# A change to a kernel

A Trainium2 kernel in Tile for eight cores. Each change is traced through the code before it is run; then its result is given, and at the end why.

## The inputs

From the reference program:

~~~python
kernel_name = 'mk_decoder_preln_d1_seqx_r4_fae1e5'
~~~

The reference program's inputs, by name, type and shape, before any split over the cores:

~~~text
x: bfloat16 [2, 1024, 256]
ctx_768: bfloat16 [2, 154, 192]
L0_attn_Wq: bfloat16 [256, 256]
L0_attn_bq: bfloat16 [256]
L0_attn_Wk: bfloat16 [256, 256]
L0_attn_bk: bfloat16 [256]
L0_attn_Wv: bfloat16 [256, 256]
L0_attn_bv: bfloat16 [256]
L0_attn_Wo: bfloat16 [256, 256]
L0_attn_bo: bfloat16 [256]
L0_xattn_w_q: bfloat16 [256, 1024]
L0_xattn_w_k: bfloat16 [192, 1024]
L0_xattn_w_v: bfloat16 [192, 1024]
L0_xattn_w_o: bfloat16 [1024, 256]
L0_xattn_b_o: bfloat16 [256]
L0_ffn_w_router: bfloat16 [16, 256]
L0_ffn_gate_up_proj: bfloat16 [16, 256, 1024]
L0_ffn_down_proj: bfloat16 [16, 512, 256]
L0_ffn_w_gate: bfloat16 [512, 256]
L0_ffn_w_up: bfloat16 [512, 256]
L0_ffn_w_down: bfloat16 [256, 512]
~~~

## The kernel

This version passes the check below.

~~~python
import concourse.bass as bass
import concourse.tile as tile
from concourse import mybir
from concourse.libnrt import PhysicalAddress, logical_to_physical_core_id
from concourse.kernels.custom_comms.operand import get_peer_info
ACT = mybir.ActivationFunctionType
ALU = mybir.AluOpType
AX = mybir.AxisListType
F32, F16, BF = mybir.dt.float32, mybir.dt.float16, mybir.dt.bfloat16
C = 64
def input_shard_spec():
    return {"x": ("core_a", None, None), "ctx_768": ("core_a", None, None)}
def kernel(tc, ins, outs):
    nc = tc.nc
    from contextlib import ExitStack
    with ExitStack() as es:
        body(nc, tc, ins, outs[0], es)
def body(nc, tc, ins, out, es):
    V, S, G, T, SP = nc.vector, nc.scalar, nc.gpsimd, nc.tensor, nc.sync
    cst = es.enter_context(tc.sbuf_pool(name="cst", bufs=1))
    wk = es.enter_context(tc.sbuf_pool(name="wk", bufs=2))
    ps = es.enter_context(tc.psum_pool(name="ps", bufs=2))
    front_cm = tc.sbuf_pool(name="front", bufs=1)
    front = front_cm.__enter__()
    NE_ = 9
    n_ = [0]
    def sb(shape, dt, name):
        return cst.tile(shape, dt, name=name)
    def fr(shape, dt, name):
        return front.tile(shape, dt, name=name)
    def tmp(shape, dt, tag, bufs=2):
        n_[0] += 1
        return wk.tile(shape, dt, name=f"{tag}_{n_[0]}", tag=tag, bufs=bufs)
    def ftmp(shape, dt, tag, bufs=2):
        n_[0] += 1
        return front.tile(shape, dt, name=f"{tag}_{n_[0]}", tag=tag, bufs=bufs)
    def psS(shape=(128, 1024), dt=F32):
        n_[0] += 1
        return ps.tile(list(shape), dt, name=f"S{n_[0]}", tag="S", bufs=2)
    def psM(shape=(128, 512), dt=F32):
        n_[0] += 1
        return ps.tile(list(shape), dt, name=f"M{n_[0]}", tag="M", bufs=2)
    def psA(shape=(128, 512), dt=F32):
        n_[0] += 1
        return ps.tile(list(shape), dt, name=f"A{n_[0]}", tag="A", bufs=2)
    x = ins["x"][0]
    x_all = fr([128, 8, 256], BF, "x_all")
    xq = fr([128, 2, 256], BF, "xq")
    xqv = x.rearrange("(t p j) d -> j p t d", p=128, j=4)
    def load_x(i, n):
        SP.dma_start(out=x_all[:, i:i + n, :], in_=x[128 * i:128 * (i + n)].rearrange("(t p) d -> p t d", p=128))
    jv = S.partition_id() % 4
    load_x(0, 1)
    S.dma_start(out=xq[:, 0, :], in_=xqv[bass.ds(jv, 1), :, 0, :].rearrange("a p d -> (a p) d"))
    load_x(1, 2)
    load_x(3, 1)
    S.dma_start(out=xq[:, 1, :], in_=xqv[bass.ds(jv, 1), :, 1, :].rearrange("a p d -> (a p) d"))
    def loadw(name, rows, cols, nm, eng=None, al=None):
        k = rows // 128
        w = (al or sb)([128, k, cols], BF, nm)
        (eng or SP).dma_start(out=w[:], in_=ins[name].rearrange("(k p) n -> p k n", p=128))
        return w
    Wk_ = loadw("L0_attn_Wk", 256, 256, "Wk_", S, al=fr)
    Wq_ = loadw("L0_attn_Wq", 256, 256, "Wq_", S, al=fr)
    bq = fr([128, 2], BF, "bq")
    SP.dma_start(out=bq[:], in_=ins["L0_attn_bq"].rearrange("(t p) -> p t", p=128), allow_slow_non_contiguous=True)
    bv = fr([128, 2], BF, "bv")
    SP.dma_start(out=bv[:], in_=ins["L0_attn_bv"].rearrange("(t p) -> p t", p=128), allow_slow_non_contiguous=True)
    ctx = ins["ctx_768"][0]
    cx0 = fr([128, 192], BF, "cx0")
    cx1 = fr([128, 192], BF, "cx1")
    SP.dma_start(out=cx0[:], in_=ctx[0:128, :])
    SP.dma_start(out=cx1[0:26, :], in_=ctx[128:154, :])
    wk2 = fr([128, 2, 1024], BF, "wk2")
    wv2 = fr([128, 2, 1024], BF, "wv2")
    def load_w2(w, nm):
        SP.dma_start(out=w[:, 0, :], in_=ins[nm][0:128, :])
        SP.dma_start(out=w[0:64, 1, :], in_=ins[nm][128:192, :])
    load_w2(wk2, "L0_xattn_w_k")
    load_x(4, 2)
    load_x(6, 2)
    Wv_ = loadw("L0_attn_Wv", 256, 256, "Wv_", S, al=fr)
    load_w2(wv2, "L0_xattn_w_v")
    def ones_select(shape, dt, name, sels):
        t = sb(shape, dt, name)
        G.memset(t[:], 1.0)
        for pat, base, cm, op in sels:
            G.affine_select(out=t[:], in_=t[:], pattern=pat, compare_op=op, fill=0.0, base=base, channel_multiplier=cm)
        return t
    idh = ones_select([128, 128], F16, "idh", [([[1, 128]], 0, -1, ALU.is_equal)])
    mhalf = sb([128, 2], F32, "mhalf")
    G.memset(mhalf[:], -0.5)
    dum = sb([128, 1], F32, "dum")
    S.activation(dum[:], mhalf[:, 0:1], ACT.Exp)
    idb = ones_select([128, 128], BF, "idb", [([[1, 128]], 0, -1, ALU.is_equal)])
    hm = ones_select([128, 8, 32], F16, "hm", [([[-16, 8], [0, 32]], 0, 1, ALU.is_ge),
                                               ([[16, 8], [0, 32]], 15, -1, ALU.is_ge)])
    wide = sb([128, 33, 4], BF, "wide")
    G.memset(wide[:], 1.0)
    G.affine_select(out=wide[:], in_=wide[:], pattern=[[4, 33], [1, 4]], compare_op=ALU.is_ge, fill=0.0,
                    base=0, channel_multiplier=-1)
    for w in (wk2, wv2):
        G.memset(w[64:128, 1, :], 0.0)
    def ln_stats(xt, mv, dep=None):
        st = tmp([128, 6], F32, "st")
        i = V.bn_stats(out=st[:], in_=xt)
        if dep is not None:
            after(i, dep)
        V.bn_aggr(out=mv, in_=st[:])
    def rstd_of(var, n, tag):
        r = tmp([128, n], F32, tag + "r", 4)
        v = tmp([128, n], F32, tag + "v", 4)
        V.tensor_scalar(out=v[:], in0=var, scalar1=1e-5, scalar2=None, op0=ALU.add)
        G.tensor_tensor(out=r[:], in0=v[:], in1=mhalf[:, 0:n], op=ALU.pow)
        return r
    KZ = sb([128, 8, 2, 128], F16, "KZ")
    KRf = sb([128, 1280], F16, "KRf")
    KR = KRf[:, 0:1024].rearrange("p (g a n) -> p g a n", g=4, a=2)
    V2 = sb([128, 16, 65], F16, "V2")
    VR = sb([128, 4, 4, 65], F16, "VR")
    def prep_ctx():
        cT = fr([128, 2, 154], BF, "cT")
        G.memset(cT[64:128, 1, :], 0.0)
        pt = psS([128, 2, 256], BF)
        T.transpose(pt[:, 0, 0:128], cx0[:, 0:128], idb[:])
        T.transpose(pt[0:64, 1, 0:128], cx0[:, 128:192], idb[:])
        T.transpose(pt[:, 0, 128:154], cx1[0:26, 0:128], idb[0:26, 0:26])
        T.transpose(pt[0:64, 1, 128:154], cx1[0:26, 128:192], idb[0:26, 0:26])
        S.copy(cT[:, 0, :], pt[:, 0, 0:154])
        S.copy(cT[0:64, 1, :], pt[0:64, 1, 0:154])
        cT4 = fr([128, 2, 4, 32], BF, "cT4")
        G.memset(cT4[:], 0.0)
        for i in range(4):
            G.tensor_copy(cT4[:, :, i, 0:26], cT[:, :, 128:154])
        yield
        G.memset(KZ[:], 0.0)
        G.memset(KRf[:], 0.0)
        for g in range(4):
            pk = psS([128, 2, 256])
            for mm in range(2):
                m = 2 * g + mm
                for k in range(2):
                    mi = T.matmul(pk[:, mm, 0:154], lhsT=wk2[:, k, 128 * m:128 * m + 128], rhs=cT[:, k, :], start=k == 0, stop=k == 1)
                    after(mi, tr1)
            ks = ftmp([128, 2, 154], F16, "ks")
            S.copy(ks[:], pk[:, :, 0:154])
            for e in range(2):
                rows = slice(64 * e, 64 * e + 64)
                G.tensor_copy(KZ[rows, 2 * g:2 * g + 2, e, :], ks[rows, :, 0:128])
                b = 256 * g + 32 * e
                G.tensor_copy(KRf[rows, b:b + 384].rearrange("p (a n) -> p a n", a=2)[:, :, 0:26], ks[rows, :, 128:154])
            yield
        G.memset(VR[:], 0.0)
        G.memset(V2[:, :, 64:65], 1.0)
        for i in range(4):
            G.memset(VR[32 * i:32 * i + 26, :, i, 64:65], 1.0)
        for c in range(2):
            cs = slice(512 * c, 512 * c + 512)
            pv1 = psS([128, 512])
            for k in range(2):
                T.matmul(pv1[:], lhsT=cT[:, k, 0:128], rhs=wv2[:, k, cs], start=k == 0, stop=k == 1)
            S.copy(V2[:, 8 * c:8 * c + 8, 0:64], pv1[:].rearrange("p (h d) -> p h d", d=64))
            yield
            pv2 = psS([128, 512])
            for k in range(2):
                T.matmul(pv2[:], lhsT=cT4[:, k].rearrange("p a b -> p (a b)"), rhs=wv2[:, k, cs], start=k == 0, stop=k == 1)
            for i in range(4):
                rows = slice(32 * i, 32 * i + 32)
                S.copy(VR[rows, 2 * c:2 * c + 2, i, 0:64],
                              pv2[rows, :].rearrange("p (g i d) -> p g i d", g=2, i=4)[:, :, i, :])
            yield
    xnT = fr([128, 2, 1024], F16, "xnT")
    xqT = fr([128, 2, 256], F16, "xqT")
    KT = fr([128, 2, 1024], F16, "KT")
    QB = fr([128, 2, 8, 256], F16, "QB")
    Va = fr([128, 8, 16, 17], F16, "Va")
    bqf = sb([128, 2], F32, "bqf")
    def after(inst, dep):
        tc.add_manual_dep(inst.ins, dep.ins.name, mybir.DependencyInfo(
            mybir.DependencyClass.NoSync, mybir.DependencyReason.DATA), reason="order")
    def xt_of(i):
        return x_all[:, i, :] if i < 8 else xq[:, i - 8, :]
    def front_stats(grp, dep=None):
        m = tmp([128, 2, 2], F32, "mv", 5)
        for a, i in enumerate(grp):
            ln_stats(xt_of(i), m[:, a, :], dep)
        return m, rstd_of(m[:, :, 1], 2, "ln1")
    def front_xT(grp, mr, psf):
        m, r = mr
        for a, i in enumerate(grp):
            xn = ftmp([128, 256], F16, "xn", 4)
            last = V.tensor_scalar(out=xn[:], in0=xt_of(i), scalar1=m[:, a, 0:1], scalar2=r[:, a:a + 1],
                                   op0=ALU.subtract, op1=ALU.mult)
            pt = psf([128, 2, 128], F16)
            for k in range(2):
                lastT = T.transpose(pt[:, k, :], xn[:, 128 * k:128 * k + 128], idh[:])
            S.copy(xnT[:, :, 128 * i:128 * i + 128] if i < 8 else xqT[:, :, 128 * (i - 8):128 * (i - 7)], pt[:])
        return last, lastT
    def kproj(i, n, psf):
        pk = psf([128, 2, 128 * n])
        for t in range(2):
            for k in range(2):
                T.matmul(pk[:, t, :], lhsT=Wk_[:, k, 128 * t:128 * t + 128], rhs=xnT[:, k, 128 * i:128 * (i + n)],
                         start=k == 0, stop=k == 1)
        V.tensor_copy(KT[:, :, 128 * i:128 * (i + n)], pk[:])
    def qproj(qt, psf):
        pq = psf([128, 2, 128])
        qT = ftmp([128, 2, 128], F16, "qT")
        for t in range(2):
            for k in range(2):
                T.matmul(pq[:, t, :], lhsT=Wq_[:, k, 128 * t:128 * t + 128], rhs=xqT[:, k, 128 * qt:128 * qt + 128],
                         start=k == 0, stop=k == 1)
            S.activation(qT[:, t, :], pq[:, t, :], ACT.Identity, bias=bqf[:, t:t + 1])
        for t in range(2):
            V.tensor_tensor(out=QB[:, t, :, 128 * qt:128 * qt + 128].rearrange("p i (a b) -> p i a b", b=32),
                            in0=qT[:, t, :].rearrange("p (a b) -> p a b", b=32).unsqueeze(1).to_broadcast([128, 8, 4, 32]),
                            in1=hm[:].unsqueeze(2).to_broadcast([128, 8, 4, 32]), op=ALU.mult)
    def vproj(i, psf):
        pv_ = psf([128, 256])
        for k in range(2):
            T.matmul(pv_[:], lhsT=xnT[:, k, 128 * i:128 * i + 128], rhs=Wv_[:, k, :], start=k == 0, stop=k == 1)
        V.tensor_copy(Va[:, i, :, 0:16], pv_[:].rearrange("p (h d) -> p h d", h=16))
    m0 = front_stats((0, 1))
    m1 = front_stats((8, 2))
    V.tensor_copy(bqf[:], bq[:])
    front_xT((0, 1), m0, psM)
    ap1, tr1 = front_xT((8, 2), m1, psA)
    qproj(0, psA)
    kproj(0, 1, psA)
    m2 = front_stats((3, 9), ap1)
    cmask = sb([128, 32], BF, "cmask")
    S.copy(cmask[:], wide[:, 0:32, bass.ds(jv, 1)].rearrange("p a b -> p (a b)"))
    G.memset(Va[:, :, :, 16:17], 1.0)
    for _ in prep_ctx():
        pass
    def front_rest():
        kproj(1, 2, psM)
        yield
        vproj(0, psM)
        front_xT((3, 9), m2, psM)
        m3 = front_stats((4, 5), ap1)
        yield
        vproj(1, psM)
        kproj(3, 1, psM)
        yield
        vproj(2, psM)
        m4 = front_stats((6, 7), ap1)
        yield
        vproj(3, psM)
        yield
        qproj(1, psM)
        front_xT((4, 5), m3, psM)
        yield
        kproj(4, 2, psM)
        front_xT((6, 7), m4, psM)
        yield
        kproj(6, 2, psM)
        yield
        for i in range(4, 8):
            vproj(i, psM)
            yield
    brow = sb([128, 2, 256], BF, "brow")
    G.memset(brow[:], 0.0)
    SP.dma_start(out=brow[0:1, 0, :], in_=ins["L0_attn_bo"].rearrange("(a n) -> a n", a=1))
    SP.dma_start(out=brow[0:1, 1, :], in_=ins["L0_xattn_b_o"].rearrange("(a n) -> a n", a=1))
    Wo_ = loadw("L0_attn_Wo", 256, 256, "Wo_")
    wq2 = loadw("L0_xattn_w_q", 256, 1024, "wq2")
    wo2 = loadw("L0_xattn_w_o", 1024, 256, "wo2")
    wrn = fr([16, 256], BF, "wrn")
    SP.dma_start(out=wrn[:], in_=ins["L0_ffn_w_router"][:, :])
    wgn = loadw("L0_ffn_w_gate", 512, 256, "wgn", al=fr)
    wun = loadw("L0_ffn_w_up", 512, 256, "wun", al=fr)
    wdn = loadw("L0_ffn_w_down", 256, 512, "wdn", al=fr)
    egu, edn = {}, {}
    def load_expert(e, al):
        egu[e] = al([128, 2, 1024], BF, f"egu{e}")
        edn[e] = al([128, 4, 256], BF, f"edn{e}")
        SP.dma_start(out=egu[e][:], in_=ins["L0_ffn_gate_up_proj"][e].rearrange("(k p) n -> p k n", p=128))
        SP.dma_start(out=edn[e][:], in_=ins["L0_ffn_down_proj"][e].rearrange("(k p) n -> p k n", p=128))
    for e in range(NE_):
        load_expert(e, sb)
    Pz = {}
    for o in (32, 64, 96):
        for r in range(2):
            Pz[o, r] = fr([128, 8, 128], BF, f"Pz{o}_{r}")
            G.memset(Pz[o, r][:, :, 0:o], 0.0)
    E0 = sb([128, 128], BF, "E0")
    G.memset(E0[:], 0.0)
    G.memset(E0[0:1, :], 1.0)
    def late_consts():
        U = ones_select([128, 128], BF, "U", [([[1, 128]], -1, -1, ALU.is_ge)])
        on128 = sb([128, 128], BF, "on128")
        G.memset(on128[:], 1.0)
        iota_s = sb([128, 1024], F16, "iota_s")
        G.iota(iota_s[:], [[1, 1024]], base=0, channel_multiplier=0, allow_small_or_imprecise_dtypes=True)
        pidx = sb([128, 8], F32, "pidx")
        G.iota(pidx[:], [[128, 8]], base=0, channel_multiplier=1, allow_small_or_imprecise_dtypes=True)
        return U, on128, iota_s, pidx
    def prep_res():
        bvb = fr([128, 2, 128], BF, "bvb")
        ib = V.tensor_copy(bvb[:], bv[:].unsqueeze(2).to_broadcast([128, 2, 128]))
        after(ib, ap1)
        pb = psM([128, 256])
        for t in range(2):
            T.matmul(pb[:], lhsT=bvb[:, t, :], rhs=Wo_[:, t, :], start=t == 0, stop=False)
        T.matmul(pb[:], lhsT=E0[:], rhs=brow[:, 0, :], start=False, stop=True)
        xr = sb([128, 2, 256], F32, "xr")
        for t in range(2):
            V.tensor_add(xr[:, t, :], xq[:, t, :], pb[:])
        return xr
    def prep_ffn():
        def tr(dst, srcs):
            pt = psA([128, len(srcs), 128], BF)
            for a, s in enumerate(srcs):
                T.transpose(pt[:, a, :], s, idb[:])
            S.copy(dst, pt[:])
        wgT = sb([128, 2, 512], BF, "wgT")
        wuT = sb([128, 2, 512], BF, "wuT")
        for wT, wn in ((wgT, wgn), (wuT, wun)):
            for k in range(2):
                tr(wT[:, k, :].rearrange("p (a b) -> p a b", a=4), [wn[:, a, 128 * k:128 * k + 128] for a in range(4)])
        wdT = sb([128, 4, 256], BF, "wdT")
        for k in range(2):
            tr(wdT[:, :, 128 * k:128 * k + 128], [wdn[:, k, 128 * a:128 * a + 128] for a in range(4)])
        return wgT, wuT, wdT
    def prep_router():
        wrT = sb([128, 2, 16], BF, "wrT")
        pt = psA([128, 2, 16], BF)
        for k in range(2):
            T.transpose(pt[:, k, :], wrn[:, 128 * k:128 * k + 128], idb[0:16, 0:16])
        S.copy(wrT[:], pt[:])
        return wrT
    pvps = [psA([128, 16, 17]) for _ in range(2)]
    x1 = sb([128, 2, 256], F32, "x1")
    nz = {32: 0, 64: 0, 96: 0}
    def scores(qt, kb, t):
        d = kb - 4 * qt
        o = max(0, 32 * d)
        s_ = psS([128, 8, 128])
        for a in range(0, 8, 4):
            T.matmul(s_[:, a:a + 4, o:], lhsT=KT[:, t, 128 * kb:128 * kb + 128],
                     rhs=QB[:, t, a:a + 4, 128 * qt + o:128 * qt + 128], start=True, stop=True)
        if o:
            P = Pz[o, nz[o] % 2]
            nz[o] += 1
        else:
            P = ftmp([128, 8, 128], BF, "P0", 3)
        S.activation(P[:, :, o:], s_[:, :, o:], ACT.Exp, scale=0.25)
        if d >= 0:
            V.tensor_tensor(out=P[:, :, o:o + 32], in0=P[:, :, o:o + 32],
                            in1=cmask[:].unsqueeze(1).to_broadcast([128, 8, 32]), op=ALU.mult)
        return P
    def pv(qt, kb, t, P):
        for h in range(8):
            T.matmul(pvps[qt][:, 8 * t + h, :], lhsT=P[:, h, :], rhs=Va[:, kb, 8 * t + h, :],
                     start=kb == 0 and t == 0 and h == 0, stop=kb == 4 * qt + 3 and t == 1 and h == 7, skip_group_check=True)
    def attention(units):
        prev = None
        for u in units:
            P = scores(*u)
            yield
            if prev:
                pv(*prev)
            prev = (*u, P)
        pv(*prev)
    def attn_out(qt):
        rl = tmp([128, 16, 1], F32, "rl")
        V.reciprocal(rl[:], pvps[qt][:, :, 16:17])
        y = tmp([128, 16, 16], F16, "y")
        V.tensor_mul(y[:], pvps[qt][:, :, 0:16], rl[:].to_broadcast([128, 16, 16]))
        yf = y[:].rearrange("p h d -> p (h d)")
        yield
        pt = psM([128, 2, 128], F16)
        for k in range(2):
            T.transpose(pt[:, k, :], yf[:, 128 * k:128 * k + 128], idh[:])
        yT = tmp([128, 2, 128], F16, "yT")
        V.tensor_copy(yT[:], pt[:])
        yield
        po = psM([128, 256])
        for k in range(2):
            T.matmul(po[:], lhsT=yT[:, k, :], rhs=Wo_[:, k, :], start=k == 0, stop=k == 1)
        V.tensor_add(x1[:, qt, :], xr[:, qt, :], po[:])
        yield
    x2 = sb([128, 2, 256], F32, "x2")
    def norm_T(src, tag):
        m_ = tmp([128, 2], F32, "mvq")
        ln_stats(src, m_[:])
        r = rstd_of(m_[:, 1:2], 1, "lnq")
        xn = tmp([128, 256], F16, tag)
        V.tensor_scalar(out=xn[:], in0=src, scalar1=m_[:, 0:1], scalar2=r[:], op0=ALU.subtract, op1=ALU.mult)
        yield
        pt = psM([128, 2, 128], F16)
        for k in range(2):
            T.transpose(pt[:, k, :], xn[:, 128 * k:128 * k + 128], idh[:])
        return xn, pt
    def cross(qt, alt):
        _, pt = yield from norm_T(x1[:, qt, :], "xn1")
        xT = tmp([128, 2, 128], F16, "xT")
        V.tensor_copy(xT[:], pt[:])
        yield
        q2 = tmp([128, 8, 128], F16, "q2")
        P2 = tmp([128, 16, 128], BF, "P2")
        PR = tmp([128, 4, 128], BF, "PR")
        for a in range(2):
            pq = psM([128, 4, 128])
            for m in range(4):
                for k in range(2):
                    T.matmul(pq[:, m, :], lhsT=wq2[:, k, 128 * (4 * a + m):128 * (4 * a + m) + 128], rhs=xT[:, k, :],
                             start=k == 0, stop=k == 1)
            for b in range(2):
                (alt if b else V.tensor_copy)(q2[:, 4 * a + 2 * b:4 * a + 2 * b + 2, :], pq[:, 2 * b:2 * b + 2, :])
            yield
        for half in range(2):
            s_ = psS([128, 8, 128])
            for a in range(8):
                h = 8 * half + a
                T.matmul(s_[:, a, :], lhsT=KZ[:, h // 2, h % 2, :], rhs=q2[:, h // 2, :], start=True, stop=True)
                if a % 4 == 3:
                    S.activation(P2[:, h - 3:h + 1, :], s_[:, a - 3:a + 1, :], ACT.Exp, scale=0.125)
            if half == 0:
                sr = psM([128, 4, 128])
                for g in range(4):
                    for mm in range(2):
                        T.matmul(sr[:, g, :], lhsT=KR[:, g, mm, :], rhs=q2[:, 2 * g + mm, :], start=mm == 0, stop=mm == 1)
                S.activation(PR[:], sr[:], ACT.Exp, scale=0.125)
            yield
        y = tmp([128, 16, 64], F16, "y2", 1)
        yf = y[:].rearrange("p h d -> p (h d)")
        yT = tmp([128, 8, 128], F16, "y2T", 1)
        rl = tmp([128, 16, 1], F32, "rl2")
        for g in range(4):
            o_ = psM([128, 4, 65])
            for i in range(4):
                T.matmul(o_[:, i, :], lhsT=P2[:, 4 * g + i, :], rhs=V2[:, 4 * g + i, :], start=i == 0, stop=False,
                         skip_group_check=True)
            T.matmul(o_[:].rearrange("p i d -> p (i d)"), lhsT=PR[:, g, :], rhs=VR[:, g].rearrange("p i d -> p (i d)"),
                     start=False, stop=True, skip_group_check=True)
            hs = slice(4 * g, 4 * g + 4)
            V.reciprocal(rl[:, hs, :], o_[:, :, 64:65])
            V.tensor_mul(y[:, hs, :], o_[:, :, 0:64], rl[:, hs, :].to_broadcast([128, 4, 64]))
            yield
            pt = psM([128, 2, 128], F16)
            for m in range(2):
                T.transpose(pt[:, m, :], yf[:, 128 * (2 * g + m):128 * (2 * g + m) + 128], idh[:])
            alt(yT[:, 2 * g:2 * g + 2, :], pt[:])
            yield
        po = psM([128, 256])
        for m in range(8):
            T.matmul(po[:], lhsT=yT[:, m, :], rhs=wo2[:, m, :], start=m == 0, stop=False)
        T.matmul(po[:], lhsT=E0[:], rhs=brow[:, 1, :], start=False, stop=True)
        V.tensor_add(x2[:, qt, :], x1[:, qt, :], po[:])
        if qt:
            S.activation(dum[:], rl[:, 15, :], ACT.Silu)
        yield
    xn2 = [None, None]
    x2T = sb([128, 2, 2, 128], F16, "x2T")
    oh = sb([128, 2, 16], BF, "oh")
    idx = sb([128, 2], F32, "idx")
    sc = sb([128, 2], F32, "sc")
    def route(qt):
        xn, pt = yield from norm_T(x2[:, qt, :], f"xn2{qt}")
        xn2[qt] = xn
        V.tensor_copy(x2T[:, :, qt, :], pt[:])
        lg = psM([128, 16])
        for k in range(2):
            T.matmul(lg[:], lhsT=x2T[:, k, qt, :], rhs=wrT[:, k, :], start=k == 0, stop=k == 1)
        ls = tmp([128, 16], F32, "ls")
        V.tensor_copy(ls[:], lg[:])
        m8 = tmp([128, 8], F32, "m8")
        V.max(out=m8[:], in_=ls[:])
        i8 = tmp([128, 8], mybir.dt.uint32, "i8")
        V.max_index(out=i8[:], in_max=m8[:], in_values=ls[:])
        V.tensor_copy(idx[:, qt:qt + 1], i8[:, 0:1])
        V.tensor_scalar(out=oh[:, qt, :], in0=iota_s[:, 0:16], scalar1=idx[:, qt:qt + 1], scalar2=None, op0=ALU.is_equal)
        th = tmp([128, 1], F32, "th")
        S.activation(th[:], m8[:, 0:1], ACT.Tanh, scale=0.5)
        V.tensor_scalar(out=sc[:, qt:qt + 1], in0=th[:], scalar1=0.5, scalar2=0.5, op0=ALU.mult, op1=ALU.add)
        yield
    def ltm(shape, dt, tag, bufs=2):
        n_[0] += 1
        return late.tile(shape, dt, name=f"{tag}_{n_[0]}", tag=tag, bufs=bufs)
    slot = sb([128, 2], F32, "slot")
    pos = sb([128, 2], F32, "pos")
    def dispatch():
        D = []
        sbc = psM([128, 256])
        for qt in range(2):
            pp = psM([128, 16])
            T.matmul(pp[:], lhsT=U[:], rhs=oh[:, qt, :], start=True, stop=qt == 0)
            if qt:
                T.matmul(pp[:], lhsT=on128[:], rhs=oh[:, 0, :], start=False, stop=True)
            jk = tmp([128, 16], F32, "jk")
            V.scalar_tensor_tensor(out=jk[:], in0=pp[:], scalar=1.0, in1=oh[:, qt, :], op0=ALU.mult, op1=ALU.mult,
                                   accum_out=pos[:, qt:qt + 1])
            V.scalar_tensor_tensor(out=slot[:, qt:qt + 1], in0=idx[:, qt:qt + 1], scalar=float(C), in1=pos[:, qt:qt + 1],
                                   op0=ALU.mult, op1=ALU.add)
            d = ltm([128, 1024], F16, "D")
            V.tensor_scalar(out=d[:], in0=iota_s[:], scalar1=slot[:, qt:qt + 1], scalar2=sc[:, qt:qt + 1],
                            op0=ALU.is_equal, op1=ALU.mult)
            D.append(d)
            sl = tmp([128, 128], F16, "sl")
            V.tensor_scalar(out=sl[:], in0=on128[:], scalar1=slot[:, qt:qt + 1], scalar2=None, op0=ALU.mult)
            T.matmul(sbc[:, 128 * qt:128 * qt + 128], lhsT=sl[:], rhs=idh[:], start=True, stop=True)
        sbs = tmp([128, 256], F16, "sbs")
        V.tensor_copy(sbs[:], sbc[:])
        for k in range(2):
            px = psS()
            for c in range(2):
                for qt in range(2):
                    T.matmul(px[:, 512 * c:512 * c + 512], lhsT=xn2[qt][:, 128 * k:128 * k + 128],
                             rhs=D[qt][:, 512 * c:512 * c + 512], start=qt == 0, stop=qt == 1)
            for c in range(2):
                (V.tensor_copy if c else S.copy)(Xd[:, k, 512 * c:512 * c + 512], px[:, 512 * c:512 * c + 512])
        for j in range(8):
            V.tensor_scalar(out=DT[:, j, :], in0=sbs[:], scalar1=pidx[:, j:j + 1], scalar2=None, op0=ALU.is_equal)
    oacc = []
    def shared():
        for qt in range(2):
            oacc.append(psA([128, 256]))
        pg = psS([128, 4, 256])
        pu = psS([128, 4, 256])
        for p_, w in ((pg, wgT), (pu, wuT)):
            for f in range(4):
                for k in range(2):
                    T.matmul(p_[:, f, :], lhsT=w[:, k, 128 * f:128 * f + 128],
                             rhs=x2T[:, k].rearrange("p a b -> p (a b)"), start=k == 0, stop=k == 1)
        sg = ltm([128, 4, 256], BF, "sg")
        S.activation(sg[:], pg[:], ACT.Silu)
        hT = ltm([128, 4, 256], BF, "hT")
        V.tensor_mul(hT[:], sg[:], pu[:])
        for qt in range(2):
            for f in range(4):
                T.matmul(oacc[qt][:], lhsT=hT[:, f, 128 * qt:128 * qt + 128], rhs=wdT[:, f, :], start=f == 0, stop=False,
                         skip_group_check=True)
    def experts():
        for pr in range(8):
            gu = psS([128, 2, 8, C])
            hs = ltm([128, 2, 4, C], BF, "hs")
            for a in range(2):
                e = 2 * pr + a
                for m in range(8):
                    for k in range(2):
                        T.matmul(gu[:, a, m, :], lhsT=egu[e][:, k, 128 * m:128 * m + 128], rhs=Xd[:, k, C * e:C * e + C],
                                 start=k == 0, stop=k == 1)
            sg = ltm([128, 2, 4, C], BF, "sge")
            S.activation(sg[:], gu[:, :, 0:4, :], ACT.Silu)
            V.tensor_mul(hs[:], sg[:], gu[:, :, 4:8, :])
            py = psM([128, 256])
            for a in range(2):
                for f in range(4):
                    T.matmul(py[64 * a:64 * a + 64, :], lhsT=hs[:, a, f, :], rhs=edn[2 * pr + a][:, f, :],
                             start=f == 0, stop=f == 3)
            ys = ltm([128, 256], F16 if False else BF, "ys")
            S.copy(ys[:], py[:])
            for qt in range(2):
                T.matmul(oacc[qt][:], lhsT=DT[:, pr, 128 * qt:128 * qt + 128], rhs=ys[:], start=False, stop=pr == 7,
                         skip_group_check=True)
    def chain(*gens):
        for g in gens:
            yield from g
    def call(f):
        f()
        yield
    def run(main, fill=()):
        fill = iter(fill)
        for _ in main:
            next(fill, None)
        for _ in fill:
            pass
    def steps(g, n):
        while True:
            for i in range(n):
                if next(g, g) is g:
                    return
            yield
    rest = front_rest()
    run(attention([(0, kb, t) for kb in range(4) for t in range(2)]), steps(rest, 2))
    xr = prep_res()
    U, on128, iota_s, pidx = late_consts()
    wrT = prep_router()
    c0 = chain(attn_out(0), cross(0, V.tensor_copy))
    att = attention([(1, kb, t) for kb in range(8) for t in range(2)])
    for _ in att:
        next(c0, None)
    run(chain(attn_out(1), cross(1, S.copy)), chain(c0, route(0)))
    wgT, wuT, wdT = prep_ffn()
    front_cm.__exit__(None, None, None)
    late = es.enter_context(tc.sbuf_pool(name="late", bufs=1, reuse_waits="tile"))
    def lt(shape, dt, name):
        return late.tile(shape, dt, name=name)
    for e in range(NE_, 16):
        load_expert(e, lt)
    DT = lt([128, 8, 256], F16, "DT")
    Xd = lt([128, 2, 1024], F16, "Xd")
    run(route(1))
    dispatch()
    shared()
    experts()
    ob = sb([128, 2, 256], BF, "ob")
    for qt in range(2):
        V.tensor_add(ob[:, qt, :], x2[:, qt, :], oacc[qt][:])
    gather(nc, tc, ob, out, lt)
def gather(nc, tc, ob, out, sb):
    SP = nc.sync
    gath = sb([128, 2, 2, 4, 256], BF, "gath")
    ov = out.rearrange("b (t p j) d -> b t p j d", p=128, j=4)
    NE = 4
    with tc.collective(replica_groups=[list(range(8))], shared_outs=[gath[:]], sems=1) as cc:
        recv = cc.sems[0]
        for arm in tc.SwitchCoreId([mybir.EngineType.Pool], n=128):
            r = arm.logical % 8
            dst = PhysicalAddress.from_phys(
                logical_to_physical_core_id(arm.logical - r, arm.node_id_4), node_id=arm.node_id_4)
            peer = get_peer_info(arm.pa, dst)
            mask, n = 0, 0
            for i in range(16):
                if peer.peer_dma_mask >> i & 1 and n < NE:
                    mask |= 1 << i
                    n += 1
            assert n == NE
            for t in range(2):
                cc.remote_dma(gath[:, r // 4, t, r % 4, :], ob[:, t, :], remote_sem=recv, pid=dst.pnc, routing_id=dst.rid,
                              dma_engine_mask=mask)
            if r == 0:
                cc.wait_inc(recv, 16 * NE, acquire=[gath[:]])
    pid = SP.partition_id()
    with tc.If(pid == 0):
        for b in range(2):
            for t in range(2):
                SP.dma_start(out=ov[b, t], in_=gath[:, b, t])
~~~

## The check

Each version is built for the chip and then run in the instruction-level simulator with its race detector on. The run must end, and the outputs must be finite and agree with the reference within bounds. A version can fail by a data race, a semaphore race, a deadlock, NaN or inf, wrong values, a read of memory that it has not written, or a refusal by the build. The simulator fills memory that was never written with NaN and refuses most reads of bytes that still belong to an earlier tile. Tile gives a tile its slot at its first write; tiles of one tag take their slots in the order in which the code first writes them, while other ready work may be reordered; a deadlock over slots is found when the kernel is built.

## Change 1, to the kernel above

~~~diff
--- before.py
+++ after.py
@@ -159,14 +159,14 @@
             pv1 = psS([128, 512])
             for k in range(2):
                 T.matmul(pv1[:], lhsT=cT[:, k, 0:128], rhs=wv2[:, k, cs], start=k == 0, stop=k == 1)
-            S.copy(V2[:, 8 * c:8 * c + 8, 0:64], pv1[:].rearrange("p (h d) -> p h d", d=64))
+            V.tensor_copy(V2[:, 8 * c:8 * c + 8, 0:64], pv1[:].rearrange("p (h d) -> p h d", d=64))
             yield
             pv2 = psS([128, 512])
             for k in range(2):
                 T.matmul(pv2[:], lhsT=cT4[:, k].rearrange("p a b -> p (a b)"), rhs=wv2[:, k, cs], start=k == 0, stop=k == 1)
             for i in range(4):
                 rows = slice(32 * i, 32 * i + 32)
-                S.copy(VR[rows, 2 * c:2 * c + 2, i, 0:64],
+                V.tensor_copy(VR[rows, 2 * c:2 * c + 2, i, 0:64],
                               pv2[rows, :].rearrange("p (g i d) -> p g i d", g=2, i=4)[:, :, i, :])
             yield
     xnT = fr([128, 2, 1024], F16, "xnT")
@@ -185,7 +185,7 @@
         for a, i in enumerate(grp):
             ln_stats(xt_of(i), m[:, a, :], dep)
         return m, rstd_of(m[:, :, 1], 2, "ln1")
-    def front_xT(grp, mr, psf):
+    def front_xT(grp, mr, psf, cp):
         m, r = mr
         for a, i in enumerate(grp):
             xn = ftmp([128, 256], F16, "xn", 4)
@@ -194,7 +194,7 @@
             pt = psf([128, 2, 128], F16)
             for k in range(2):
                 lastT = T.transpose(pt[:, k, :], xn[:, 128 * k:128 * k + 128], idh[:])
-            S.copy(xnT[:, :, 128 * i:128 * i + 128] if i < 8 else xqT[:, :, 128 * (i - 8):128 * (i - 7)], pt[:])
+            cp(xnT[:, :, 128 * i:128 * i + 128] if i < 8 else xqT[:, :, 128 * (i - 8):128 * (i - 7)], pt[:])
         return last, lastT
     def kproj(i, n, psf):
         pk = psf([128, 2, 128 * n])
@@ -223,8 +223,8 @@
     m0 = front_stats((0, 1))
     m1 = front_stats((8, 2))
     V.tensor_copy(bqf[:], bq[:])
-    front_xT((0, 1), m0, psM)
-    ap1, tr1 = front_xT((8, 2), m1, psA)
+    front_xT((0, 1), m0, psM, S.copy)
+    ap1, tr1 = front_xT((8, 2), m1, psA, S.copy)
     qproj(0, psA)
     kproj(0, 1, psA)
     m2 = front_stats((3, 9), ap1)
@@ -237,7 +237,7 @@
         kproj(1, 2, psM)
         yield
         vproj(0, psM)
-        front_xT((3, 9), m2, psM)
+        front_xT((3, 9), m2, psM, V.tensor_copy)
         m3 = front_stats((4, 5), ap1)
         yield
         vproj(1, psM)
@@ -249,10 +249,10 @@
         vproj(3, psM)
         yield
         qproj(1, psM)
-        front_xT((4, 5), m3, psM)
+        front_xT((4, 5), m3, psM, V.tensor_copy)
         yield
         kproj(4, 2, psM)
-        front_xT((6, 7), m4, psM)
+        front_xT((6, 7), m4, psM, V.tensor_copy)
         yield
         kproj(6, 2, psM)
         yield
@@ -313,7 +313,7 @@
             pt = psA([128, len(srcs), 128], BF)
             for a, s in enumerate(srcs):
                 T.transpose(pt[:, a, :], s, idb[:])
-            S.copy(dst, pt[:])
+            V.tensor_copy(dst, pt[:])
         wgT = sb([128, 2, 512], BF, "wgT")
         wuT = sb([128, 2, 512], BF, "wuT")
         for wT, wn in ((wgT, wgn), (wuT, wun)):
@@ -546,8 +546,8 @@
             S.activation(sg[:], gu[:, :, 0:4, :], ACT.Silu)
             V.tensor_mul(hs[:], sg[:], gu[:, :, 4:8, :])
             py = psM([128, 256])
-            for a in range(2):
-                for f in range(4):
+            for f in range(4):
+                for a in range(2):
                     T.matmul(py[64 * a:64 * a + 64, :], lhsT=hs[:, a, f, :], rhs=edn[2 * pr + a][:, f, :],
                              start=f == 0, stop=f == 3)
             ys = ltm([128, 256], F16 if False else BF, "ys")
@@ -580,9 +580,13 @@
     wrT = prep_router()
     c0 = chain(attn_out(0), cross(0, V.tensor_copy))
     att = attention([(1, kb, t) for kb in range(8) for t in range(2)])
-    for _ in att:
-        next(c0, None)
-    run(chain(attn_out(1), cross(1, S.copy)), chain(c0, route(0)))
+    for n, _ in enumerate(att):
+        if n < 9:
+            next(c0, None)
+    c1 = chain(attn_out(1), cross(1, S.copy))
+    for _ in range(3):
+        next(c1)
+    run(c1, chain(c0, route(0)))
     wgT, wuT, wdT = prep_ffn()
     front_cm.__exit__(None, None, None)
     late = es.enter_context(tc.sbuf_pool(name="late", bufs=1, reuse_waits="tile"))
~~~

### Trace

1. Hunks in order.
- `prep_ctx`: five PSUM-to-SBUF copies per `c` move from ScalarE to VectorE, writing V2 and VR and reading `pv1`, `pv2` (tag S).
- `front_xT` gains `cp`. The first two calls pass `S.copy`, the other three `V.tensor_copy`. Buffers are `xnT` and `xqT`, tags M and A.
- `tr` in `prep_ffn`: the copy out of tag A moves to VectorE.
- `experts`: the loops over `a` and `f` swap. This touches `py` (tag M), rows 0-63 and 64-127.
- Driver: `c0` advances only 9 times beside `att`, `c1` advances 3 times alone, then `run(c1, chain(c0, route(0)))`. This touches tags M, S, y2, y2T, q2, P2, PR and others.

2. Are the moved copies legal? VectorE reads PSUM in any dtype and writes SBUF here. `V2` and `VR` take fp32 to F16; `xnT` takes F16 from an F16 transpose; `wgT` takes BF. Each has a single PSUM input. `V2[:, :, 64:65]` still comes from the memset, and `VR` is still zeroed first. Tile generates the waits from the accesses, so the change of engine needs no handwritten wait. All five `front_xT` calls carry a fourth argument. This closes.

3. Do the moved copies contradict a manual edge? `after(i, ap1)` holds later VectorE stats behind a `tensor_scalar` of `front_xT((8, 2))`. `after(mi, tr1)` holds the K matmuls behind its transposes. Both sources belong to calls that still use `S.copy` and precede `prep_ctx`. Neither waits on a moved copy, so no cycle arises.

4. Experts swap. The new order is (f=0,a=0), (f=0,a=1), (f=1,a=0) up to (f=3,a=1). Two groups are now open at once in one bank. Does the `start` of a=1 clear the bits of a=0? On the Trainium skill's PSUM page, a first matmul clears the bank only in the 32-partition quadrants it writes. Rows 0-63 are quadrants 0 and 1; rows 64-127 are quadrants 2 and 3. The bits of a=0 survive, and at f=1 both halves accumulate. Both use K=128, so they are column tiles and not different row tiles. The sums are unchanged.

5. Yield counts. `attn_out` yields 3 times. `cross` yields after xn, after `xT`, after a=0, after a=1, after half=0 and after half=1: that is 6. Then come two per g (8) and one after `po`, for 15 in total. `att` yields 16 times, one per unit. In the old driver, `c0` took 16 = 3 + 6 + 7, which stops after the first part of g=3. The old `run` then spent three main trips on `attn_out(1)`, during which `c0` finished. The two `cross` bodies barely met.

6. New counts. n = 0..8 gives `c0` 9 steps: 3 + 6, which stops right after half=1. Its `y`, tag "y2", has not been created. `c1` takes 3 steps, exactly `attn_out(1)`. In `run`, each trip steps main and then fill:
- trip 1: main xn of cross(1); fill g0 first part, where y(0) is first written.
- trip 2: main xT; fill g0 second part, where yT(0) is first written.
- trips 3 and 4: main q2 for a=0 and a=1; fill g1.
- trips 5 and 6: main half=0 and half=1; fill g2.
- trip 7: main g0 first part of cross(1), the first write of y(1); fill g3 first part of cross(0), which still writes y(0).
- trip 8: main g0 second part, transposes of y(1) and first write of yT(1); fill g3 second part, transposes of y(0) and a write of yT(0).
- trip 9: main g1 first part; fill `po` of cross(0), reading yT(0).

7. Does y2 have a second slot? `y = tmp([128, 16, 64], F16, "y2", 1)` gives one, and `yT = tmp([128, 8, 128], F16, "y2T", 1)` also gives one. The first `V.tensor_mul(y[:, hs, :], ...)` of cross(1) must wait until y(0) is released. A release depends on all accessors, which include the g=3 multiply (fill 7) and the g=3 transposes (fill 8), both written later in the code.

8. Could reordering rescue this by letting cross(0) go ahead? Tag M has two slots, and its first writes in code order are: o1g0 (main 7), o0g3 (fill 7), pt1g0 (main 8), pt0g3 (fill 8), o1g1 (main 9), po0 (fill 9).
- o1g0 takes one slot. Its reader, the multiply into y(1), is blocked on the y2 slot, so that M slot stays held.
- o0g3 takes the other slot once pt0g2 is released. Its reciprocal and multiply into y(0) can run, so that slot comes free.
- pt1g0 comes next in tag M. Its first write is `T.transpose(pt[:, m, :], yf[...])` with y(1) as input, and it cannot run before the multiply into y(1).
- pt0g3 stands behind pt1g0 in the order of tag M.

9. Following the circle: the multiply into y(1) needs the release of y(0). That release needs the g=3 transposes of cross(0) into pt0g3. pt0g3 needs pt1g0 written first. pt1g0 needs the multiply into y(1). Every link is printed, and the free M slot does not help because the tag's order is fixed.

10. Is the second single-slot tag also caught? yT(1) is first written in main 8, while yT(0) is still written in fill 8 and read by `po` in fill 9. It has the same shape of dependence, behind the first circle.

11. Other shared tags between the two bodies: q2, P2, PR, xT and rl2 have two slots for two tiles, which suffices. Tag S for cross(1) takes its tiles after those of cross(0) are already read by the Exp activations. `lnq` temporaries have four slots. None of these adds a circle.

12. Weighing: the engine moves and the interleaved `py` groups hold. The overlap of both `cross` bodies around the single y2 slot gives a dependency circle that does not depend on timing. Since slots are assigned at build, it should be met there, before any value is computed. The forecast is a deadlock.

Verdict before the run: it deadlocks (chance of passing: 4 in 100).

### Result

The version deadlocked.

~~~text
concourse.bass_interp.DeadlockException: Deadlock detected!
Tile y2_165_1083 (needed by I-1093, InstTensorTensor from kernel.py::440) is waiting for a slot of tag 'y2' of pool 'wk' (bufs=1); all of that tag's slots are held by y2_146_982.
If the tiles on a line above must be live at the same time, raise bufs= for their tag or give some of them another tag.
Core 0, ins I-1103, InstMatmult from kernel.py::444 deadlocked waiting for instruction I-1093, InstTensorTensor from kernel.py::440 to complete in instruction I-1103
Core 0, ins I-1104, InstMatmult from kernel.py::444 deadlocked waiting for instruction I-1093, InstTensorTensor from kernel.py::440 to complete in instruction I-1104
Core 0, ins I-1104, InstMatmult from kernel.py::444 deadlocked waiting for instruction I-1103, InstMatmult from kernel.py::444 to start in instruction I-1104
Core 0, ins I-1105, InstTensorCopy from kernel.py::445 deadlocked waiting for instruction I-1104, InstMatmult from kernel.py::444 to complete in instruction I-1105
Core 0, ins I-1105, InstTensorCopy from kernel.py::445 deadlocked waiting for instruction I-1103, InstMatmult from kernel.py::444 to complete in instruction I-1105
Core 0, ins I-1107, InstMatmult from kernel.py::444 deadlocked waiting for instruction I-1103, InstMatmult from kernel.py::444 to start in instruction I-1107
Core 0, ins I-1109, InstTensorCopy from kernel.py::445 deadlocked waiting for instruction I-11
~~~

## Trying a fix

Steps 7 to 9 found it: `y2_165_1083` is y(1), `y2_146_982` is y(0), and I-1093 is the blocked multiply ahead of transposes I-1103 and I-1104. Both single-slot tags, y2 and step 10's y2T, need a slot per body.

~~~diff
--- before.py
+++ after.py
@@ -425,7 +425,7 @@
                 S.activation(PR[:], sr[:], ACT.Exp, scale=0.125)
             yield
-        y = tmp([128, 16, 64], F16, "y2", 1)
+        y = tmp([128, 16, 64], F16, "y2", 2)
         yf = y[:].rearrange("p h d -> p (h d)")
-        yT = tmp([128, 8, 128], F16, "y2T", 1)
+        yT = tmp([128, 8, 128], F16, "y2T", 2)
         rl = tmp([128, 16, 1], F32, "rl2")
         for g in range(4):
~~~

Each tag has two tiles in all, so neither waits for a release; every tag M tile is read in the step that writes it. The slots add 4096 bytes per partition, to about 203800 of roughly 212990 when `late` is open. The remaining risk is a fault hidden so far, chiefly the interleaved `py` groups under the simulator's group check, although their quadrants are disjoint. A pass is likely. Chance of passing: 85 in 100.

The patched version passed the check.

The run confirms that two slots for each tag close the fault, and that the swapped `py` loops pass the group check; the patched version was not run on a chip. The patch cures the fault, keeps the whole change and gives up 4096 bytes per partition. The cause says of both tags "need a slot per body". That is proven for y2 only: by the printed order y2T closes no circle, and no run tested `"y2", 2` alone.

## Why change 1 failed

The rule is the check's own: a tile takes its slot at its first write, and tiles of one tag are first written in code order. So an older tile whose slot the newer one must take has to be releasable without anything that waits for the newer one.

In the passing kernel the same one-slot lines stood. There `c0` took 16 steps beside `att` and finished its groups during `attn_out(1)`, before `cross(1)` began.

On a chip. The build stops while the instructions are being ordered, so no program exists and nothing reaches a chip.

The trace in hindsight. Step 10 is false. Steps 5 to 9 hold and decided the forecast: 3 + 6 steps for `c0`, trip 7 as the meeting point, and the tag M order that keeps the last group's transposes of `cross(0)` behind those of `cross(1)`.

Step 10 claims the same shape of dependence for "y2T", but no circle closes there. The release of yT(0) needs `po` of `cross(0)`, whose tag M tile comes after pt1g0, pt0g3 and o1g1. With a second `y` slot, pt1g0 can be written and holds one M slot while its copy waits for yT(0). The other slot passes from pt0g3 to o1g1 to `po`, and none of these needs yT(1).

The patched version gives "y2T" a second slot too, so its run does not test this reading. It keeps the moved copies and the swapped `py` loops, so the check accepts both, as steps 2 to 4 forecast.

To carry over. When a driver change interleaves two generator bodies that used to run one after the other, list every tag that has fewer slots than the tiles the two bodies write under it. For each, check that the last use of the tile whose slot is taken over is written before the first write of the tile that takes it, counting the yields trip by trip. Where it is not, follow the order of the other shared tags, PSUM tags included, to see whether a circle closes.
